# A change to a kernel

A Trainium2 kernel in raw Bass. Each change is traced through the code before it is run; then its result is given, and at the end why.

## The inputs

From the reference program:

~~~python
kernel_name = 'mk_metaformer_d1_conv_nchw256_r4_f9a9d7'
~~~

The reference program's inputs, by name, type and shape:

~~~text
x: float32 [8, 64, 32, 32]
L0_conv_w_in: float32 [16, 64]
L0_conv_w_out: float32 [64, 16]
L0_conv_bin_weights: float32 [16, 8, 3]
L0_ffn_gate_w: float32 [64, 16]
L0_ffn_gate_b: float32 [16]
L0_ffn_w1: float32 [16, 64, 128]
L0_ffn_w2: float32 [16, 64, 128]
L0_ffn_w3: float32 [16, 128, 64]
~~~

## The kernel

This version passes the check below. Parts that the changes do not touch are left out, as marked.

~~~python
from contextlib import ExitStack
import numpy as np
import concourse.bass as bass
from concourse import mybir
F32 = mybir.dt.float32
F16 = mybir.dt.float16
BF16 = mybir.dt.bfloat16
ALU = mybir.AluOpType
ACT = mybir.ActivationFunctionType
AX_X = mybir.AxisListType.X
B, C, H, W = 8, 64, 32, 32
M = 16
N_ANGLES, RADIUS_WIDTH, OVERLAP = 8, 8, 1.5
N_RADII = max(H // 2, W // 2) // RADIUS_WIDTH + 1
AR = N_ANGLES * N_RADII
E, HID = 16, 128
P = 128
G = B // 2
PIX = H * W
COLS = G * PIX
BLK = 512
NBLK = COLS // BLK
QUADS, KT, QPIX = 4, 2, PIX // 4
CHUNKS = 16
TOK = COLS * 2 // CHUNKS
SUB = TOK // P
TILES = CHUNKS * SUB
HT = TILES // 2
BT = TILES // NBLK
PTILES = TILES // 2
TOKW = P + 2 * M + 2
EPS_CONV_LN, EPS_FFN_LN, EPS_MAG = 1e-6, 1e-5, 1e-8
SQRT_MIN = 2.0 ** -116
WSCALE = 64.0
HSCALE = 8.0
FAR = 1e30
MEANS_AT = 4
EXP_AT = 6
DPARTS = 3
DROWS = DPARTS * 2 * E
LO_LAG, DOWN_LAG = 1, 4
SLOTS = 4
FIN_AT = DOWN_LAG + 3
def first_chunk(c):
    return isinstance(c, int) and c == 0
def wait_past(eng, semaphore, value):
    if not isinstance(value, int) or value > 0:
        eng.wait_ge(semaphore, value)
def over_chunks(eng, chunk):
    chunk(0)
    with eng.Fori(1, CHUNKS) as c:
        chunk(c)
def before(c, e, lag):
    if e >= lag:
        return c, e - lag
    return None if first_chunk(c) else (c - 1, e - lag + E)
def hartley_tables():
    xy = np.arange(QPIX)
# ... lines 59 to 69 left out
    tile = lambda t: np.ascontiguousarray(t.reshape(KT, P, 4, QPIX).transpose(1, 0, 2, 3).reshape(P, -1).astype(np.float32))
    return tile(fwd), tile(neg), tile(inv)
def bin_table():
    f = np.float32
    y = np.arange(H, dtype=f)[:, None] - f(H // 2)
    x = np.arange(W, dtype=f)[None, :] - f(W // 2)
    r = np.sqrt(y * y + x * x)
    theta = (np.arctan2(y, x) + f(np.pi)) % f(np.pi)
    ridx = np.clip(np.floor(r / f(RADIUS_WIDTH)).astype(np.int32), 0, N_RADII - 1)
    delta = np.pi / N_ANGLES
    half = OVERLAP * delta / 2.0
# ... lines 81 to 91 left out
def constant_tile():
    eye = np.eye(P)
    mean = np.kron(np.eye(2), np.full((C, C), 1.0 / C))
    rev = np.broadcast_to((E - np.arange(E))[None, :, None], (P, E, HT)).reshape(P, -1)
    merge = np.zeros((2, C, 2, 2, C))
    for h in range(2):
        merge[:, np.arange(C), h, h, np.arange(C)] = 1
    return np.ascontiguousarray(np.concatenate([eye, eye - mean, mean, merge.reshape(P, 2 * P), rev], 1).astype(np.float32))
def selector_table():
    sel = np.tile(np.eye(E), (DPARTS * 2, 1))[:, :, None]
    return np.ascontiguousarray(np.broadcast_to(sel, (DROWS, E, P)).reshape(DROWS, -1).astype(np.float32))
def build(nc, x, w_in, w_out, bin_w, gate_w, gate_b, w1, w2, w3, t_const, t_fwd, t_neg, t_inv, t_bins, t_sel, out):
    ctx = ExitStack()
    with ctx:
        def sb(name, shape, dt=F32):
            return ctx.enter_context(nc.sbuf_tensor(name, shape, dt))
        def sem(name):
            return ctx.enter_context(nc.semaphore(name))
# ... lines 110 to 136 left out
        w1_raw = sb("w1_raw", [P, E, HID])
# ... lines 138 to 144 left out
        sel = sb("sel", [DROWS, E, P], BF16)
        xs = sb("xs", [P, COLS])
        scratch = sb("scratch", [P, 4, 2, BLK])
        xq = scratch[:, :, :, :].rearrange("p a b n -> p (a b n)")
        ct = sb("ct", [P, PTILES, TOKW])
        ssq1, std1, rstd1, rstd1_1 = (sb(n, [P, TILES]) for n in ("ssq1", "std1", "rstd1", "rstd1_1"))
# ... lines 151 to 157 left out
        mag = sb("mag", [P, 2, BLK])
        rmag, unit, unit1, zed = (scratch[:, k, :, :] for k in range(4))
        filt = sb("filt", [P, 4, QPIX])
        enh = sb("enh", [P, 4, QPIX])
# ... lines 162 to 171 left out
        top = sb("top", [P, 2, HT], BF16)
        gap, ratio, total = (sb(n, [P, 2, HT]) for n in ("gap", "ratio", "total"))
        wt = sb("wt", [P, 2, 2, HT])
        wt_parts = sb("wt_parts", [P, 2, DPARTS, 2, HT], BF16)
        disp_parts = w23_raw[:, :].bitcast(BF16).rearrange("p (k a b e t) -> p k a b e t", k=2, a=DPARTS, b=2, e=E)
        gated = fold1[:, :, :, :].rearrange("p a b n -> p a (b n)")
        both = [t[:, k, :] for t in (pw, pwc) for k in range(2)]
        hid = power[:, :, :, :].rearrange("p a b n -> p (a b) n")
        hid_hi, hid_lo = (t[:, :, :].rearrange("p a n -> p (a n)").bitcast(F16).rearrange("p (k n) -> p k n", k=SLOTS)
                          for t in (filt, enh))
        ffn_hi, ffn_lo = sb("ffn_hi", [P, TOK], F16), sb("ffn_lo", [P, TOK], F16)
        res = sb("res", [P, 2 * P])
        bank = [ctx.enter_context(nc.psum_tensor(f"bank{i}", [P, BLK], F32)) for i in range(6)]
        sums = ctx.enter_context(nc.psum_tensor("sums", [P, 2, BLK], F32))
        bank += [sums[:, k, :] for k in range(2)]
        def sum_bank(c):
            return bank[6 + c % 2] if isinstance(c, int) else sums[:, bass.ds(c % 2, 1), :].rearrange("p o n -> p (o n)")
        in_win, in_wout, in_bw, in_cst, in_gate = (sem(n) for n in ("in_win", "in_wout", "in_bw", "in_cst", "in_gate"))
        in_x = [sem(f"in_x{n}") for n in range(NBLK)]
        in_fwd, in_neg, in_inv, in_bins = sem("in_fwd"), sem("in_neg"), sem("in_inv"), sem("in_bins")
        in_w1, in_w2, in_w3 = sem("in_w1"), sem("in_w2"), sem("in_w3")
        zeroed, eps_set = sem("zeroed"), sem("eps_set")
        dve_own, pool_own = sem("dve_own"), sem("pool_own")
        id16_set, bw_set = sem("id16_set"), sem("bw_set")
        wraw_done, whi_done, wsplit = sem("wraw_done"), sem("whi_done"), sem("wsplit")
        gate_set = sem("gate_set")
        in_rev, rev_set, in_centre, centre_set, wide_set, w_ps, w_set = (sem(n) for n in ("in_rev", "rev_set", "in_centre", "centre_set", "wide_set", "w_ps", "w_set"))
        xq_done, ct_ps, sq_done, ct_done, ssq1_done, std1_done, rstd1_done, rstd1_1_done, base_done = (
            sem(n) for n in ("xq_done", "ct_ps", "sq_done", "ct_done", "ssq1_done", "std1_done", "rstd1_done",
                             "rstd1_1_done", "base_done"))
        fold_done, dft_done, gain_done = (sem(n) for n in ("fold_done", "dft_done", "gain_done"))
        pow_a, pow_sum, ln_done, mag_done, filt_done, filt_tp, filt_to, inv_done = (
            sem(n) for n in ("pow_a", "pow_sum", "ln_done", "mag_done", "filt_done", "filt_tp", "filt_to", "inv_done"))
        even_out, enh_done, means_ps, mean1_done, x1t_done, x1_ps, x1_done = (sem(n) for n in ("even_out", "enh_done", "means_ps", "mean1_done", "x1t_done", "x1_ps", "x1_done"))
        cen_ps, cen_done, censq_done, ssq_done, stdt_done, rstdt_done = (
            sem(n) for n in ("cen_ps", "cen_done", "censq_done", "ssq_done", "stdt_done", "rstdt_done"))
        tok_done, hi_done, lo_done, xp_ps, xp_done = (sem(n) for n in ("tok_done", "hi_done", "lo_done", "xp_ps", "xp_done"))
        in_sel, sel_set, dt_ps, dt_even, dt_odd = (sem(n) for n in ("in_sel", "sel_set", "dt_ps", "dt_even", "dt_odd"))
        lg_done, lg_out, gap_done, ratio_done, disp_done = (sem(n) for n in ("lg_done", "lg_out", "gap_done", "ratio_done", "disp_done"))
        h1_done, h2_done, bcast_done, silu_done, both_done, hid_done, hidhi_done, hidlo_done = (
            sem(n) for n in ("h1_done", "h2_done", "bcast_done", "silu_done", "both_done", "hid_done", "hidhi_done",
                             "hidlo_done"))
        down_done, ffnhi_done, ffn_done, fin_done, res_done, stored = (
            sem(n) for n in ("down_done", "ffnhi_done", "ffn_done", "fin_done", "res_done", "stored"))
        x_v = x.rearrange("(g h) c a b -> (h c) g (a b)", h=2)
        out_v = out.rearrange("(g h) c a b -> (h c) g (a b)", h=2)
        x_img = xs[:, :].rearrange("p (n k x q y) -> p n k q x y", n=NBLK, k=KT, q=2, y=16)
        ct_cen = ct[:, :, 0:P].rearrange("p u (h c) -> p u h c", h=2)
        weight_parts = ((w1_raw[:, :, :], w1_hi[:, :, :], w1_lo[:, :, :]), (w2_raw, w2_hi[:, :, :], w2_lo[:, :, :]),
                        (w3_raw, w3_parts[:, :, 0, :], w3_parts[:, :, 1, :]))
        def mean_cols(t):
            return t.rearrange("p (h c) -> p h c", h=2)[:, :, 0]
        def per_tile(t, width):
            return t.rearrange("p (u h) -> p u h", h=2).unsqueeze(3).to_broadcast([P, t.shape[-1] // 2, 2, width])
        block = ctx.enter_context(nc.Block())
        @block.sync
        def _(sp):
            sp.dma_start(cst[:, P:3 * P], t_const[:, P:3 * P]).then_inc(in_centre, 16)
            for n in range(NBLK):
                if n == 2:
                    sp.dma_start(cst[:, 0:P], t_const[:, 0:P]).then_inc(in_cst, 16)
                    sp.dma_start(cst[:, 3 * P:5 * P], t_const[:, 3 * P:5 * P]).then_inc(in_cst, 16)
                sp.dma_start(xs[:, n * BLK:(n + 1) * BLK], x_v[:, n // 2, (n % 2) * BLK:(n % 2 + 1) * BLK]).then_inc(in_x[n], 16)
            sp.dma_start(fwd, t_fwd.rearrange("p (k c n) -> p k c n", k=KT, c=4)).then_inc(in_fwd, 16)
            sp.dma_start(neg, t_neg.rearrange("p (k c n) -> p k c n", k=KT, c=4)).then_inc(in_neg, 16)
            sp.dma_start(bins, t_bins).then_inc(in_bins, 16)
            for n, (w, raw) in enumerate(((w1, w1_raw), (w2, w2_raw))):
                for h in range(2):
                    sp.dma_start(raw[h * C:(h + 1) * C, :, :], w).then_inc((in_w1, in_w2)[n], 16)
            sp.dma_start(inv, t_inv.rearrange("p (k c n) -> p k c n", k=KT, c=4)).then_inc(in_inv, 16)
            sp.dma_start(w3_raw, w3).then_inc(in_w3, 16)
            sp.dma_start(rev_raw[:, :], t_const[:, 5 * P:]).then_inc(in_rev, 16)
            for h in range(2):
                sp.dma_start(gate_raw[h * C:(h + 1) * C, :], gate_w).then_inc(in_gate, 16)
            sp.dma_start(gate_b_all[:, :], gate_b.rearrange("(o e) -> o e", o=1).to_broadcast([P, E])).then_inc(in_gate, 16)
            sp.wait_ge(wsplit, 1)
            sp.dma_start(sel_raw, t_sel.rearrange("p (e n) -> p e n", e=E)).then_inc(in_sel, 16)
            def store(c):
                sp.wait_ge(res_done, c + 2)
                g, q = c // (PIX // (2 * P)), c % (PIX // (2 * P))
                dst = out_v[:, bass.ds(g, 1), bass.ds(q * (2 * P), 2 * P)].rearrange("p o n -> p (o n)")
                sp.dma_start(dst, res[:, :]).then_inc(stored, 16)
            with sp.Fori(0, CHUNKS) as c:
                store(c)
            sp.wait_ge(stored, 16 * CHUNKS)
        @block.scalar
        def _(act):
            def load_table(func):
                nc.scalar.activation(warm[:, :], eps_conv[:, :], func)
            act.wait_ge(eps_set, 2)
            act.wait_ge(zeroed, 1)
            for h in range(2):
                act.dma_start(w_in_bd[h * C:(h + 1) * C, h * M:(h + 1) * M], w_in).then_inc(in_win, 16)
            load_table(ACT.Sqrt)
            def squares(n):
                if n >= 2:
                    act.wait_ge(ssq1_done, n - 1)
                for k in range(2):
                    act.wait_ge(ct_ps, 2 * n + k + 1)
                    nc.scalar.activation(cen_sq[:, n % 2, k * 2 * P:(k + 1) * 2 * P].rearrange("p (u n) -> p u n", u=2),
                                         bank[(2 * n + k) % 6][:, 0:2 * TOKW].rearrange("p (u n) -> p u n", u=2)[:, :, 0:P],
                                         ACT.Square).then_inc(sq_done, 1)
            for n in range(NBLK):
                act.wait_ge(in_x[n], 16)
                for k in range(KT):
                    last = nc.scalar.copy(xq[:, (2 * n + k) * 2 * P:(2 * n + k + 1) * 2 * P].rearrange("p (q x y) -> p q x y", q=2, y=16),
                                          x_img[:, n, k, :, :, :])
                last.then_inc(xq_done, 1)
                if n == 0:
                    act.wait_ge(w_ps, 1)
                    nc.scalar.copy(cw[:, P:P + 2 * M], bank[7][:, 0:2 * M]).then_inc(w_set, 1)
                else:
                    squares(n - 1)
            squares(NBLK - 1)
            act.wait_ge(ssq1_done, NBLK)
            nc.scalar.activation(std1[:, :], ssq1[:, :], ACT.Sqrt, bias=eps_conv[:, :], scale=1.0 / C).then_inc(std1_done, 1)
            act.wait_ge(w_ps, 2)
            nc.scalar.copy(w_outs[:, :], bank[7][:, 0:P])
            for g in range(G):
                rows = slice(2 * M * g, 2 * M * (g + 1))
                last = nc.scalar.copy(w_mean[rows, g, :], mean_cols(bank[7][rows, P:2 * P]))
            last.then_inc(w_set, 1)
            def high_weights(n):
                raw, hi, _ = weight_parts[n]
                act.wait_ge((in_w1, in_w2, in_w3)[n], (32, 32, 16)[n])
                nc.scalar.activation(raw, raw, ACT.Copy, scale=WSCALE).then_inc(wraw_done, 1)
                act.wait_ge(wraw_done, n + 1)
                nc.scalar.copy(hi, raw).then_inc(whi_done, 1)
            high_weights(0)
            load_table(ACT.Ln)
            def powers(k):
                act.wait_ge(dft_done, k + 1)
                nc.scalar.activation(power[:, k, 0, :], bank[k][:, :], ACT.Square)
                nc.scalar.activation(power[:, k, 1, :], bank[2 + k][:, :], ACT.Square).then_inc(pow_a, 1)
            def log_power(k):
                act.wait_ge(pow_sum, k + 1)
                nc.scalar.activation(mag[:, k, :], pwc[:, k, :], ACT.Ln, scale=0.5).then_inc(ln_done, 1)
            def inverse_magnitude(k):
                act.wait_ge(ln_done, k + 1)
                nc.scalar.activation(rmag[:, k, :], mag[:, k, :], ACT.Exp, scale=-0.5).then_inc(mag_done, 1)
# ... lines 312 to 319 left out
            for k in range(2):
                act.wait_ge(filt_tp, k + 1)
                nc.scalar.copy(filt_t[:, 2 * k:2 * k + 2, :, :], bank[4 + k][:, :].rearrange("p (c k n) -> p c k n", c=2, k=KT)).then_inc(filt_to, 1)
                if k == 0:
                    act.wait_ge(in_sel, 16)
                    nc.scalar.copy(sel[:, :, :], sel_raw).then_inc(sel_set, 1)
            load_table(ACT.Sqrt)
            act.wait_ge(inv_done, 1)
            nc.scalar.copy(half_b[:, :], bank[0][:, :]).then_inc(even_out, 1)
            def high(n):
                act.wait_ge(tok_done, n + 1)
                if n >= 2:
                    act.wait_ge(xp_ps, n - 1)
                nc.scalar.copy(parts[:, n % 2, :, 0, :], tok[:, n % 2, :, :]).then_inc(hi_done, 1)
            def transposed_out(n):
                act.wait_ge(xp_ps, n + 1)
                nc.scalar.copy(xp[:, 2 * n:2 * n + 2, :].rearrange("p c n -> p (c n)"),
                               bank[4 + n % 2][:, :].bitcast(F16)).then_inc(xp_done, 1)
            for n in range(NBLK + 3):
                if n < NBLK:
                    act.wait_ge(cen_done, n + 1)
                    if n >= 2:
                        act.wait_ge(ssq_done, n - 1)
                    nc.scalar.activation(cen_sq[:, n % 2, :].rearrange("p (u n) -> p u n", u=4), ct[:, 4 * n:4 * n + 4, 0:P],
                                         ACT.Square).then_inc(censq_done, 1)
                if 1 <= n <= NBLK:
                    cols = slice(BT * (n - 1), BT * n)
                    act.wait_ge(ssq_done, n)
                    nc.scalar.activation(std_t[:, cols], ssq[:, cols], ACT.Sqrt, bias=eps_ffn[:, :], scale=1.0 / C).then_inc(stdt_done, 1)
                if 2 <= n < NBLK + 2:
                    high(n - 2)
                if n >= 3:
                    transposed_out(n - 3)
            def x1_out(n):
                act.wait_ge(x1_ps, n + 1)
                nc.scalar.copy(xs[:, n * BLK:(n + 1) * BLK], bank[n % 4][:, :]).then_inc(x1_done, 1)
            def gap_exponential(k):
                act.wait_ge(gap_done, k + 1)
                nc.scalar.activation(ratio[:, k, :], gap[:, k, :], ACT.Exp).then_inc(ratio_done, 1)
            def weights_out(n):
                act.wait_ge(dt_ps, n + 1)
                nc.scalar.copy(dt[:, 2 * n:2 * n + 2, :].rearrange("p c n -> p (c n)"),
                               bank[4 + n % 4][0:DROWS, :].bitcast(BF16)).then_inc(dt_odd, 1)
            load_table(ACT.Exp)
            gap_exponential(0)
            for n in range(EXP_AT):
                x1_out(n)
            gap_exponential(1)
            for n in range(EXP_AT, NBLK):
                x1_out(n)
            load_table(ACT.Silu)
            for n in range(1, CHUNKS // 2, 2):
                weights_out(n)
            def high_part(c, e):
                n = E * c + e
                act.wait_ge(hid_done, n + 1)
                wait_past(act, down_done, n - SLOTS + 1)
                nc.scalar.copy(hid_hi[:, e % SLOTS, :], hid[:, e % SLOTS, :]).then_inc(hidhi_done, 1)
            def chunk_sum(c):
                act.wait_ge(down_done, E * (c + 1))
                wait_past(act, fin_done, c)
                nc.scalar.activation(ffn_hi[:, :], sum_bank(c), ACT.Copy, scale=1.0 / (WSCALE * HSCALE)).then_inc(ffnhi_done, 1)
            def chunk(c):
                for e in range(E):
                    n = E * c + e
                    act.wait_ge(h1_done, n + 1)
                    wait_past(act, both_done, n - 1)
                    nc.scalar.activation(gated[:, e % 2, :], bank[e % 2][:, :], ACT.Silu, scale=1.0 / WSCALE).then_inc(silu_done, 1)
                    if ce := before(c, e, LO_LAG):
                        high_part(*ce)
                    if e == DOWN_LAG and not first_chunk(c):
                        chunk_sum(c - 1)
            over_chunks(act, chunk)
            for e in range(E - LO_LAG, E):
                high_part(CHUNKS - 1, e)
            chunk_sum(CHUNKS - 1)
        @block.tensor
        def _(pe):
            pe.wait_ge(in_centre, 16)
            pe.wait_ge(in_win, 16 * 2)
            nc.tensor.matmul(bank[7][:, 0:2 * M], centre, w_in_bd[:, :], start=True, stop=True).then_inc(w_ps, 1)
            pe.wait_ge(centre_set, 1)
            pe.wait_ge(w_set, 1)
            for m in range(PTILES // 2):
# ... lines 404 to 406 left out
                for k in range(2):
                    col = (2 * m + k) * P
                    last = nc.tensor.matmul(bank[m % 6][:, k * TOKW:(k + 1) * TOKW], xq[:, col:col + P], cw[:, :], start=True, stop=True)
                last.then_inc(ct_ps, 1)
            pe.wait_ge(wide_set, 1)
            pe.wait_ge(w_set, 1)
            nc.tensor.matmul(bank[7][:, 0:2 * P], w_out_all[:, :], cst[:, P:3 * P], start=True, stop=True).then_inc(w_ps, 1)
            pe.wait_ge(bw_set, 1)
            pe.wait_ge(in_bins, 16)
            pe.wait_ge(w_set, 2)
            for k in range(2):
                last = nc.tensor.matmul(bank[6 + k][:, :], bw_cols[:, :, :].rearrange("a b m -> a (b m)"),
                                        bins[:, k * BLK:(k + 1) * BLK], start=True, stop=True)
            last.then_inc(gain_done, 1)
            pe.wait_ge(in_fwd, 16)
# ... lines 422 to 449 left out
            def project_back(n):
                g, qx = n // 2, n % 2
                rows = slice(2 * M * g, 2 * M * (g + 1))
                pe.wait_ge(enh_done, qx + 1)
                if n >= 3:
                    pe.wait_ge(cen_done, n - 2)
                for u in range(4):
                    kt, qy = u // 2, u % 2
                    last = nc.tensor.matmul(bank[n % 3][:, u * P:(u + 1) * P], enh[rows, 2 * qx + qy, kt * P:(kt + 1) * P],
                                            w_outs[rows, :], start=True, stop=True)
                last.then_inc(cen_ps, 1)
            def transpose_parts(n):
                pe.wait_ge(lo_done, n + 1)
                if n >= 2:
                    pe.wait_ge(xp_done, n - 1)
                for s in range(BT):
                    last = nc.tensor.transpose(bank[4 + n % 2][:, :].bitcast(F16)[:, s * P:(s + 1) * P],
                                               parts[:, n % 2, s, :, :].rearrange("p a c -> p (a c)"), ident16[:, :])
                last.then_inc(xp_ps, 1)
            def logits(n):
                pe.wait_ge(xp_done, n + 1)
                for t in range(BT * n, BT * (n + 1)):
                    c, s = t // SUB, t % SUB
                    dst = bank[6 + t * E // BLK][:, t * E % BLK:t * E % BLK + E]
                    lhs = xp[:, c, s * P:(s + 1) * P]
                    nc.tensor.matmul(dst, lhs, gate_hi[:, :], start=True, stop=False)
                    last = nc.tensor.matmul(dst, lhs, gate_lo[:, :], start=False, stop=True)
                last.then_inc(lg_done, 1)
            for n in range(3):
                project_back(n)
            pe.wait_ge(id16_set, 1)
            pe.wait_ge(gate_set, 1)
            for n in range(NBLK):
                if n + 3 < NBLK:
                    project_back(n + 3)
                transpose_parts(n)
                if n >= 1:
                    logits(n - 1)
                if n == MEANS_AT:
                    for u in range(PIX // P):
                        qx, kt, qy = u // 4, u // 2 % 2, u % 2
                        last = nc.tensor.matmul(bank[3][:, u * B:(u + 1) * B], enh[:, 2 * qx + qy, kt * P:(kt + 1) * P],
                                         w_mean[:, :, :].rearrange("p g h -> p (g h)"), start=True, stop=True)
                    last.then_inc(means_ps, 1)
            logits(NBLK - 1)
            def transpose_weights(k):
                pe.wait_ge(disp_done, k + 1)
                for n in range(4 * k, 4 * k + 4):
                    if n >= 4:
                        pe.wait_ge((dt_even, dt_odd)[n % 2], n // 2 - 1)
                    if n == 3:
                        pe.wait_ge(lg_out, 2)
                    for s in range(2 * SUB):
                        last = nc.tensor.transpose(bank[4 + n % 4][0:DROWS, :].bitcast(BF16)[:, s * P:(s + 1) * P],
                                                   disp_parts[:, k, :, :, :, 2 * SUB * (n % 4) + s].rearrange("p a b e -> p (a b e)"),
                                                   identb[:, :])
                    last.then_inc(dt_ps, 1)
            for n in range(NBLK):
                pe.wait_ge(x1t_done, n + 1)
                if n == 3:
                    pe.wait_ge(mean1_done, 1)
                if n >= 4:
                    pe.wait_ge(x1_done, n - 3)
                for u in range(4):
                    last = nc.tensor.transpose(bank[n % 4][:, u * P:(u + 1) * P], ct[:, 4 * n + u, 0:P], ident)
                last.then_inc(x1_ps, 1)
            for k in range(2):
                transpose_weights(k)
            pe.wait_ge(wsplit, 3)
            pe.wait_ge(sel_set, 1)
            pe.wait_ge(dt_even, CHUNKS // 4)
            pe.wait_ge(dt_odd, CHUNKS // 4)
            def down(c, e, step=None):
                n = E * c + e
                pe.wait_ge(hidhi_done, n + 1)
                if e == 0:
                    wait_past(pe, res_done, c)
                lhs = w3_parts[:, e, :, :].rearrange("p a c -> p (a c)")
                nc.tensor.matmul(sum_bank(c), lhs, hid_hi[:, e % SLOTS, :], start=(e == 0), stop=False)
                pe.wait_ge(hidlo_done, n + 1)
                if step is not None:
                    wait_past(pe, hid_done, step - 1)
                nc.tensor.matmul(sum_bank(c), lhs, hid_lo[:, e % SLOTS, :], start=False, stop=(e == E - 1)).then_inc(down_done, 1)
            def merge_parts(c):
                pe.wait_ge(ffn_done, c + 1)
                for h in range(2):
                    for part in (ffn_hi, ffn_lo):
                        cols = part[:, :].rearrange("p (j h n) -> p j h n", h=2, n=P)[:, :, h, :]
                        last = nc.tensor.matmul(sum_bank(c)[:, 0:2 * P], merge16[:, h, :], cols,
                                                start=(h == 0 and part is ffn_hi), stop=(h == 1 and part is ffn_lo))
                last.then_inc(fin_done, 1)
            def chunk(c):
                tokens = xp[:, bass.ds(c, 1), :].rearrange("p o n -> p (o n)")
                weights = dt[:, bass.ds(c, 1), :].rearrange("p o n -> p (o n)")
                for e in range(E):
                    n = E * c + e
                    wait_past(pe, silu_done, n - 1)
                    nc.tensor.matmul(bank[e % 2][:, :], w1_hi[:, e, :], tokens, start=True, stop=False)
                    nc.tensor.matmul(bank[e % 2][:, :], w1_lo[:, e, :], tokens, start=False, stop=True).then_inc(h1_done, 1)
                    wait_past(pe, both_done, n - 1)
                    nc.tensor.matmul(bank[2 + e % 2][:, :], w2_hi[:, e, :], tokens, start=True, stop=False)
                    nc.tensor.matmul(bank[2 + e % 2][:, :], w2_lo[:, e, :], tokens, start=False, stop=True).then_inc(h2_done, 1)
                    if ce := before(c, e, DOWN_LAG):
                        down(*ce, step=n)
                    else:
                        wait_past(pe, hid_done, n - 1)
                    nc.tensor.matmul(bank[4 + e % 2][:, :], sel[:, e, :], weights, start=True, stop=True).then_inc(bcast_done, 1)
                    if e == FIN_AT and not first_chunk(c):
                        merge_parts(c - 1)
            over_chunks(pe, chunk)
            for e in range(E - DOWN_LAG, E):
                down(CHUNKS - 1, e)
            merge_parts(CHUNKS - 1)
        @block.vector
        def _(dve):
            own = [0]
            def step(ins):
                own[0] += 1
                ins.then_inc(dve_own, 1)
                dve.wait_ge(dve_own, own[0])
# ... lines 570 to 586 left out
            nc.vector.tensor_copy(w_out_all[:, :].rearrange("p (g m) -> p g m", g=G),
                                  w_out_bd[:, :].unsqueeze(1).to_broadcast([P, G, 2 * M])).then_inc(wide_set, 1)
            dve.wait_ge(in_bw, 16)
            nc.vector.tensor_copy(bw_cols[:, :, :], bw_rows[:, :].unsqueeze(1).to_broadcast([AR, B, M])).then_inc(bw_set, 1)
            dve.wait_ge(in_cst, 16 * 2)
            nc.vector.tensor_copy(ident16[:, :], ident)
# ... lines 593 to 599 left out
            def over_columns(out_tile):
                pairs = out_tile.rearrange("p (a b) n -> p a b n", a=2)
                nc.vector.tensor_tensor(pairs[:, :, 0, :], fold1[:, :, 0, :], fold1[:, :, 1, :], ALU.add)
                return nc.vector.tensor_tensor(pairs[:, :, 1, :], fold1[:, :, 0, :], fold1[:, :, 1, :], ALU.subtract)
# ... lines 604 to 610 left out
            def power_sum(k):
                dve.wait_ge(pow_a, k + 1)
                step(nc.vector.tensor_tensor(pw[:, k, :], power[:, k, 0, :], power[:, k, 1, :], ALU.add))
                nc.vector.tensor_scalar(pwc[:, k, :], pw[:, k, :], 2 * SQRT_MIN, None, ALU.max).then_inc(pow_sum, 1)
            def apply_filter(k):
                dve.wait_ge(mag_done, k + 1)
                step(nc.vector.tensor_tensor(unit[:, k, :], bank[k][:, :], rmag[:, k, :], ALU.mult))
                step(nc.vector.scalar_tensor_tensor(unit1[:, k, :], pw[:, k, :], 0.0, unit[:, k, :], ALU.is_equal, ALU.add))
                step(nc.vector.scalar_tensor_tensor(zed[:, k, :], unit1[:, k, :], EPS_MAG, bank[k][:, :], ALU.mult, ALU.add))
                nc.vector.tensor_tensor(filt[:, 2 * k:2 * k + 2, :].rearrange("p c n -> p (c n)"), zed[:, k, :], bank[6 + k][:, :],
                                        ALU.mult).then_inc(filt_done, 1)
            for k in range(2):
                power_sum(k)
# ... lines 624 to 636 left out
            for n in range(NBLK + 2):
# ... lines 638 to 646 left out
                if n >= 2:
# ... lines 648 to 653 left out
                    nc.vector.tensor_tensor(tok[:, b % 2, :, :].rearrange("p (u h) c -> p u h c", h=2), ct_cen[:, 4 * b:4 * b + 4, :, :],
                                            per_tile(rstd_t[:, BT * b:BT * (b + 1)], C), ALU.mult).then_inc(tok_done, 1)
            dve.wait_ge(means_ps, 1)
            nc.vector.tensor_tensor(mean1[:, :].rearrange("p (g u h) -> p g u h", g=G, h=2),
                                    bank[3][:, 0:TILES].rearrange("p (u g h) -> p g u h", g=G, h=2),
                                    ct[:, :, P + 2 * M:TOKW].rearrange("p (g u) h -> p g u h", g=G), ALU.add).then_inc(mean1_done, 1)
            def route(k):
                def over_experts(t):
                    return t[:, k, :].unsqueeze(1).to_broadcast([P, E, HT])
                def largest_of(t, largest):
                    return nc.vector.tensor_reduce(largest[:, k, :], t[:, k, :, :].rearrange("p e t -> p t e"), AX_X, ALU.max)
                def first_of(onehot, logit, largest):
                    step(nc.vector.tensor_tensor(cand[:, k, :, :], logit[:, k, :, :], over_experts(largest), ALU.is_equal))
                    step(nc.vector.tensor_tensor(cand[:, k, :, :], cand[:, k, :, :], rev_iota[:, :, :], ALU.mult))
                    step(largest_of(cand, top))
                    step(nc.vector.tensor_tensor(onehot, cand[:, k, :, :], over_experts(top), ALU.is_equal))
                dve.wait_ge(lg_done, (k + 1) * NBLK // 2)
                nc.vector.scalar_tensor_tensor(lg[:, k, :, :], bank[6 + k][:, :].rearrange("p (t e) -> p e t", e=E), 1.0 / WSCALE,
                                               gate_b_all[:, :].unsqueeze(2).to_broadcast([P, E, HT]), ALU.mult, ALU.add).then_inc(lg_out, 1)
                dve.wait_ge(lg_out, k + 1)
                step(largest_of(lg, m1))
                first_of(chosen[:, k, 0, :, :], lg, m1)
                step(nc.vector.scalar_tensor_tensor(lg2[:, k, :, :], chosen[:, k, 0, :, :], -FAR, lg[:, k, :, :], ALU.mult, ALU.add))
                step(largest_of(lg2, m2))
                nc.vector.tensor_tensor(gap[:, k, :], m2[:, k, :], m1[:, k, :], ALU.subtract).then_inc(gap_done, 1)
                first_of(chosen[:, k, 1, :, :], lg2, m2)
                dve.wait_ge(ratio_done, k + 1)
                step(nc.vector.tensor_scalar(total[:, k, :], ratio[:, k, :], 1.0, WSCALE / HSCALE, ALU.add, ALU.mult))
                step(nc.vector.reciprocal(wt[:, k, 0, :], total[:, k, :]))
                step(nc.vector.tensor_tensor(wt[:, k, 1, :], wt[:, k, 0, :], ratio[:, k, :], ALU.mult))
                parts_of = [wt_parts[:, k, part, :, :] for part in range(DPARTS)]
                step(nc.vector.tensor_copy(parts_of[0], wt[:, k, :, :]))
                step(nc.vector.tensor_tensor(wt[:, k, :, :], wt[:, k, :, :], parts_of[0], ALU.subtract))
                step(nc.vector.tensor_copy(parts_of[1], wt[:, k, :, :]))
                step(nc.vector.tensor_tensor(parts_of[2], wt[:, k, :, :], parts_of[1], ALU.subtract))
                if k == 0:
                    dve.wait_ge(wsplit, 3)
                for choice in range(2):
                    for part in range(DPARTS):
                        last = nc.vector.tensor_tensor(disp_parts[:, k, part, choice, :, :], chosen[:, k, choice, :, :],
                                                       wt_parts[:, k, part, choice, :].unsqueeze(1).to_broadcast([P, E, HT]), ALU.mult)
                last.then_inc(disp_done, 1)
            def weights_out(n):
                dve.wait_ge(dt_ps, n + 1)
                nc.vector.tensor_copy(dt[:, 2 * n:2 * n + 2, :].rearrange("p c n -> p (c n)"),
                                      bank[4 + n % 4][0:DROWS, :].bitcast(BF16)).then_inc(dt_even, 1)
            route(0)
            route(1)
            for n in range(0, CHUNKS // 2, 2):
                weights_out(n)
            def weigh(c, e):
                n = E * c + e
                dve.wait_ge(bcast_done, n + 1)
                dve.wait_ge(both_done, n + 1)
                wait_past(dve, hidlo_done, n - SLOTS + 1)
                nc.vector.tensor_tensor(hid[:, e % SLOTS, :], bank[4 + e % 2][:, :], both[e % SLOTS], ALU.mult).then_inc(hid_done, 1)
            def sum_low_part(c):
                dve.wait_ge(ffnhi_done, c + 1)
                nc.vector.scalar_tensor_tensor(ffn_lo[:, :], sum_bank(c), 1.0 / (WSCALE * HSCALE), ffn_hi[:, :],
                                               ALU.mult, ALU.subtract).then_inc(ffn_done, 1)
            def result(c):
                dve.wait_ge(fin_done, c + 1)
                wait_past(dve, stored, 16 * c)
                quads, x1 = (t.rearrange("p (q x y) -> p q x y", q=2, y=16)
                             for t in (sum_bank(c)[:, 0:2 * P], xs[:, bass.ds(2 * P * c, 2 * P)]))
                nc.vector.tensor_tensor(res[:, :].rearrange("p (x q y) -> p q x y", q=2, y=16), quads, x1, ALU.add).then_inc(res_done, 1)
            def chunk(c):
                for e in range(E):
                    n = E * c + e
                    if ce := before(c, e, 1):
                        weigh(*ce)
                    dve.wait_ge(silu_done, n + 1)
                    dve.wait_ge(h2_done, n + 1)
                    wait_past(dve, hid_done, n - SLOTS + 1)
                    nc.vector.tensor_tensor(both[e % SLOTS], bank[2 + e % 2][:, :], gated[:, e % 2, :], ALU.mult).then_inc(both_done, 1)
                    if e == DOWN_LAG + 1 and not first_chunk(c):
                        sum_low_part(c - 1)
                    if e == FIN_AT + 1 and not first_chunk(c):
                        result(c - 1)
            over_chunks(dve, chunk)
            weigh(CHUNKS - 1, E - 1)
            sum_low_part(CHUNKS - 1)
            result(CHUNKS - 1)
        @block.gpsimd
        def _(pool):
# ... lines 739 to 742 left out
            pool.wait_ge(rstd1_done, 1)
            nc.gpsimd.tensor_scalar(rstd1_1[:, :], rstd1[:, :], 1.0, None, ALU.add).then_inc(rstd1_1_done, 1)
            pool.wait_ge(rstd1_1_done, 1)
            for n in range(NBLK):
                nc.gpsimd.tensor_tensor(ct_cen[:, 4 * n:4 * n + 4, :, :], ct_cen[:, 4 * n:4 * n + 4, :, :],
                                        per_tile(rstd1_1[:, BT * n:BT * (n + 1)], C), ALU.mult).then_inc(base_done, 1)
            pool.wait_ge(in_gate, 16 * 3)
            nc.gpsimd.tensor_scalar(gate_raw[:, :], gate_raw[:, :], WSCALE, None, ALU.mult).then_inc(pool_own, 1)
            pool.wait_ge(pool_own, 1)
            nc.gpsimd.tensor_copy(gate_hi[:, :], gate_raw[:, :]).then_inc(pool_own, 1)
# ... lines 753 to 768 left out
            def low_part(c, e):
                n = E * c + e
                pool.wait_ge(hidhi_done, n + 1)
                wait_past(pool, down_done, n - SLOTS + 1)
                nc.gpsimd.tensor_tensor(hid_lo[:, e % SLOTS, :], hid[:, e % SLOTS, :], hid_hi[:, e % SLOTS, :],
                                        ALU.subtract).then_inc(hidlo_done, 1)
            def chunk(c):
                for e in range(E):
                    low_part(c, e)
            over_chunks(pool, chunk)
_INS = ["x", "L0_conv_w_in", "L0_conv_w_out", "L0_conv_bin_weights", "L0_ffn_gate_w", "L0_ffn_gate_b",
        "L0_ffn_w1", "L0_ffn_w2", "L0_ffn_w3"]
def kernel(**inputs):
# ... lines 782 to 792 left out
    for name, a in list(laid_out.items()) + list(tables.items()):
        a = np.ascontiguousarray(a)
        arrays[f"in_{name}"] = a
        args.append(nc.dram_tensor(f"in_{name}", a.shape, mybir.dt.from_np(a.dtype), kind="ExternalInput").ap())
    args.append(nc.dram_tensor("out", (B, C, H, W), F32, kind="ExternalOutput").ap())
# ... lines 798 to 801 left out
~~~

## The check

Each version is built for the chip and then run in the instruction-level simulator with its race detector on. The run must end, and the outputs must be finite and agree with the reference within bounds. A version can fail by a data race, a semaphore race, a deadlock, NaN or inf, wrong values, a read of memory that it has not written, or a refusal by the build. The simulator fills memory that was never written with NaN and refuses most reads of bytes that still belong to an earlier tile.

## Change 1, to the kernel above

~~~diff
--- before.py
+++ after.py
@@ -40,6 +40,7 @@
 DROWS = DPARTS * 2 * E
 LO_LAG, DOWN_LAG = 1, 4
 SLOTS = 4
+WROWS = E // 2
 FIN_AT = DOWN_LAG + 3
 def first_chunk(c):
     return isinstance(c, int) and c == 0
@@ -181,9 +182,14 @@
                           for t in (filt, enh))
         ffn_hi, ffn_lo = sb("ffn_hi", [P, TOK], F16), sb("ffn_lo", [P, TOK], F16)
         res = sb("res", [P, 2 * P])
+        rows_dram = nc.dram_tensor("weight_rows", (CHUNKS, WROWS, TOK), F32).ap()
+        row_slots = w1_raw[0:WROWS, :, :].rearrange("p e n -> p (e n)").rearrange("p (k n) -> p k n", n=TOK)
+        wide = scratch[:, :, :, :].rearrange("p a b n -> p (a b) n")
         bank = [ctx.enter_context(nc.psum_tensor(f"bank{i}", [P, BLK], F32)) for i in range(6)]
         sums = ctx.enter_context(nc.psum_tensor("sums", [P, 2, BLK], F32))
         bank += [sums[:, k, :] for k in range(2)]
+        def weights_bank(c, e):
+            return bank[4 + (e % 2 if first_chunk(c) else e // 2 % 2)]
         def sum_bank(c):
             return bank[6 + c % 2] if isinstance(c, int) else sums[:, bass.ds(c % 2, 1), :].rearrange("p o n -> p (o n)")
         in_win, in_wout, in_bw, in_cst, in_gate = (sem(n) for n in ("in_win", "in_wout", "in_bw", "in_cst", "in_gate"))
@@ -206,8 +212,9 @@
         cen_ps, cen_done, censq_done, ssq_done, stdt_done, rstdt_done = (
             sem(n) for n in ("cen_ps", "cen_done", "censq_done", "ssq_done", "stdt_done", "rstdt_done"))
         tok_done, hi_done, lo_done, xp_ps, xp_done = (sem(n) for n in ("tok_done", "hi_done", "lo_done", "xp_ps", "xp_done"))
-        in_sel, sel_set, dt_ps, dt_even, dt_odd = (sem(n) for n in ("in_sel", "sel_set", "dt_ps", "dt_even", "dt_odd"))
+        in_sel, sel_set, dt_ps, dt_act, dt_dve = (sem(n) for n in ("in_sel", "sel_set", "dt_ps", "dt_act", "dt_dve"))
         lg_done, lg_out, gap_done, ratio_done, disp_done = (sem(n) for n in ("lg_done", "lg_out", "gap_done", "ratio_done", "disp_done"))
+        row_ps, row_out, row_stored, wide_a, wide_b = (sem(n) for n in ("row_ps", "row_out", "row_stored", "wide_a", "wide_b"))
         h1_done, h2_done, bcast_done, silu_done, both_done, hid_done, hidhi_done, hidlo_done = (
             sem(n) for n in ("h1_done", "h2_done", "bcast_done", "silu_done", "both_done", "hid_done", "hidhi_done",
                              "hidlo_done"))
@@ -246,12 +253,34 @@
             sp.dma_start(gate_b_all[:, :], gate_b.rearrange("(o e) -> o e", o=1).to_broadcast([P, E])).then_inc(in_gate, 16)
             sp.wait_ge(wsplit, 1)
             sp.dma_start(sel_raw, t_sel.rearrange("p (e n) -> p e n", e=E)).then_inc(in_sel, 16)
+            def store_row(c):
+                sp.wait_ge(row_out, c)
+                sp.dma_start(rows_dram[c, :, :], row_slots[:, c % SLOTS, :]).then_inc(row_stored, 16)
+            def load_wide(c, h):
+                half = slice(h * WROWS // 2, (h + 1) * WROWS // 2)
+                src = rows_dram[bass.ds(c, 1), half, :].to_broadcast([P, WROWS // 2, TOK])
+                sp.dma_start(wide[:, half, :], src).then_inc((wide_a, wide_b)[h], 16)
             def store(c):
                 sp.wait_ge(res_done, c + 2)
                 g, q = c // (PIX // (2 * P)), c % (PIX // (2 * P))
                 dst = out_v[:, bass.ds(g, 1), bass.ds(q * (2 * P), 2 * P)].rearrange("p o n -> p (o n)")
                 sp.dma_start(dst, res[:, :]).then_inc(stored, 16)
-            with sp.Fori(0, CHUNKS) as c:
+            for c in range(1, CHUNKS // 2):
+                store_row(c)
+            sp.wait_ge(row_stored, 16)
+            sp.wait_ge(disp_done, 2)
+            for h in range(2):
+                load_wide(1, h)
+            for c in range(CHUNKS // 2, CHUNKS):
+                store_row(c)
+            sp.wait_ge(row_stored, 16 * (CHUNKS - 1))
+            with sp.Fori(1, CHUNKS - 1) as c:
+                sp.wait_ge(hid_done, E * c + E // 2)
+                load_wide(c + 1, 0)
+                store(c - 1)
+                sp.wait_ge(hid_done, E * c + E - 1)
+                load_wide(c + 1, 1)
+            for c in range(CHUNKS - 2, CHUNKS):
                 store(c)
             sp.wait_ge(stored, 16 * CHUNKS)
         @block.scalar
@@ -359,16 +388,26 @@
             def weights_out(n):
                 act.wait_ge(dt_ps, n + 1)
                 nc.scalar.copy(dt[:, 2 * n:2 * n + 2, :].rearrange("p c n -> p (c n)"),
-                               bank[4 + n % 4][0:DROWS, :].bitcast(BF16)).then_inc(dt_odd, 1)
+                               bank[4 + n % 4][0:DROWS, :].bitcast(BF16)).then_inc(dt_act, 1)
+            def row(c):
+                act.wait_ge(row_ps, c)
+                if c > SLOTS:
+                    act.wait_ge(row_stored, 16 * (c - SLOTS))
+                src = bank[(c - 1) % 4] if c < CHUNKS // 2 else bank[7]
+                nc.scalar.copy(row_slots[:, c % SLOTS, :], src[0:WROWS, :]).then_inc(row_out, 1)
             load_table(ACT.Exp)
             gap_exponential(0)
             for n in range(EXP_AT):
                 x1_out(n)
+            for n in range(CHUNKS // 4):
+                weights_out(n)
             gap_exponential(1)
             for n in range(EXP_AT, NBLK):
                 x1_out(n)
+            for c in range(1, CHUNKS // 2):
+                row(c)
             load_table(ACT.Silu)
-            for n in range(1, CHUNKS // 2, 2):
+            for n in range(CHUNKS // 4 + 1, CHUNKS // 2, 2):
                 weights_out(n)
             def high_part(c, e):
                 n = E * c + e
@@ -387,6 +426,8 @@
                     nc.scalar.activation(gated[:, e % 2, :], bank[e % 2][:, :], ACT.Silu, scale=1.0 / WSCALE).then_inc(silu_done, 1)
                     if ce := before(c, e, LO_LAG):
                         high_part(*ce)
+                    if first_chunk(c) and e < CHUNKS // 2:
+                        row(CHUNKS // 2 + e)
                     if e == DOWN_LAG and not first_chunk(c):
                         chunk_sum(c - 1)
             over_chunks(act, chunk)
@@ -496,7 +537,7 @@
                 pe.wait_ge(disp_done, k + 1)
                 for n in range(4 * k, 4 * k + 4):
                     if n >= 4:
-                        pe.wait_ge((dt_even, dt_odd)[n % 2], n // 2 - 1)
+                        pe.wait_ge(dt_act, n - 3)
                     if n == 3:
                         pe.wait_ge(lg_out, 2)
                     for s in range(2 * SUB):
@@ -513,12 +554,21 @@
                 for u in range(4):
                     last = nc.tensor.transpose(bank[n % 4][:, u * P:(u + 1) * P], ct[:, 4 * n + u, 0:P], ident)
                 last.then_inc(x1_ps, 1)
-            for k in range(2):
-                transpose_weights(k)
+            def weight_row(c, dst):
+                nc.tensor.matmul(dst[0:WROWS, :], sel[:, 0:E:2, 0], dt[:, c, :], start=True, stop=True).then_inc(row_ps, 1)
+            transpose_weights(0)
+            pe.wait_ge(sel_set, 1)
+            pe.wait_ge(x1_done, NBLK)
+            pe.wait_ge(dt_act, CHUNKS // 4)
+            for c in range(1, CHUNKS // 2):
+                if c > 4:
+                    pe.wait_ge(row_out, c - 4)
+                weight_row(c, bank[(c - 1) % 4])
+            transpose_weights(1)
             pe.wait_ge(wsplit, 3)
-            pe.wait_ge(sel_set, 1)
-            pe.wait_ge(dt_even, CHUNKS // 4)
-            pe.wait_ge(dt_odd, CHUNKS // 4)
+            pe.wait_ge(dt_act, CHUNKS // 4 + CHUNKS // 8)
+            pe.wait_ge(dt_dve, CHUNKS // 8)
+            pe.wait_ge(row_out, CHUNKS // 2 - 1)
             def down(c, e, step=None):
                 n = E * c + e
                 pe.wait_ge(hidhi_done, n + 1)
@@ -549,11 +599,17 @@
                     wait_past(pe, both_done, n - 1)
                     nc.tensor.matmul(bank[2 + e % 2][:, :], w2_hi[:, e, :], tokens, start=True, stop=False)
                     nc.tensor.matmul(bank[2 + e % 2][:, :], w2_lo[:, e, :], tokens, start=False, stop=True).then_inc(h2_done, 1)
+                    by_dma = e % 2 == 0 and not first_chunk(c)
                     if ce := before(c, e, DOWN_LAG):
-                        down(*ce, step=n)
+                        down(*ce, step=None if by_dma else n)
                     else:
                         wait_past(pe, hid_done, n - 1)
-                    nc.tensor.matmul(bank[4 + e % 2][:, :], sel[:, e, :], weights, start=True, stop=True).then_inc(bcast_done, 1)
+                    if not by_dma:
+                        nc.tensor.matmul(weights_bank(c, e)[:, :], sel[:, e, :], weights, start=True, stop=True).then_inc(bcast_done, 1)
+                    if first_chunk(c) and e < CHUNKS // 2:
+                        other = CHUNKS // 2 + e
+                        pe.wait_ge(row_out, other - 1)
+                        weight_row(other, bank[7])
                     if e == FIN_AT and not first_chunk(c):
                         merge_parts(c - 1)
             over_chunks(pe, chunk)
@@ -696,17 +752,22 @@
             def weights_out(n):
                 dve.wait_ge(dt_ps, n + 1)
                 nc.vector.tensor_copy(dt[:, 2 * n:2 * n + 2, :].rearrange("p c n -> p (c n)"),
-                                      bank[4 + n % 4][0:DROWS, :].bitcast(BF16)).then_inc(dt_even, 1)
+                                      bank[4 + n % 4][0:DROWS, :].bitcast(BF16)).then_inc(dt_dve, 1)
             route(0)
             route(1)
-            for n in range(0, CHUNKS // 2, 2):
+            for n in range(CHUNKS // 4, CHUNKS // 2, 2):
                 weights_out(n)
             def weigh(c, e):
                 n = E * c + e
-                dve.wait_ge(bcast_done, n + 1)
+                if first_chunk(c) or e % 2:
+                    dve.wait_ge(bcast_done, n + 1 if first_chunk(c) else E + (c - 1) * (E // 2) + e // 2 + 1)
+                    weights = weights_bank(c, e)[:, :]
+                else:
+                    dve.wait_ge((wide_a, wide_b)[e * 2 // E], 16 * c)
+                    weights = wide[:, e // 2, :]
                 dve.wait_ge(both_done, n + 1)
                 wait_past(dve, hidlo_done, n - SLOTS + 1)
-                nc.vector.tensor_tensor(hid[:, e % SLOTS, :], bank[4 + e % 2][:, :], both[e % SLOTS], ALU.mult).then_inc(hid_done, 1)
+                nc.vector.tensor_tensor(hid[:, e % SLOTS, :], weights, both[e % SLOTS], ALU.mult).then_inc(hid_done, 1)
             def sum_low_part(c):
                 dve.wait_ge(ffnhi_done, c + 1)
                 nc.vector.scalar_tensor_tensor(ffn_lo[:, :], sum_bank(c), 1.0 / (WSCALE * HSCALE), ffn_hi[:, :],
~~~

### Trace

1. The diff in order, contents only.
 - Constants: `WROWS = E // 2` = 8.
 - Buffers: DRAM tensor `rows_dram` [16, 8, 512] F32. `row_slots` is a view of `w1_raw[0:8]` as four slots of 512 floats. `wide` is a view of `scratch` as [128, 8, 512]. `weights_bank` picks bank 4 or 5.
 - Semaphores: `dt_even`/`dt_odd` become `dt_dve`/`dt_act`; `row_ps`, `row_out`, `row_stored`, `wide_a`, `wide_b` are new.
 - SP: `store_row`, `load_wide`, and a new loop around `store`.
 - ACT: `weights_out(0..3)` moves ahead of `gap_exponential(1)`; rows 1..7 come before Silu and rows 8..15 inside chunk 0; `weights_out(5)` and `(7)` stay.
 - PE: `weight_row` into banks 0..3, then bank 7; the broadcast matmul is dropped for even e after chunk 0, together with its `hid_done` wait.
 - DVE: `weights_out(4)` and `(6)`; `weigh` reads either PSUM or `wide`.

2. Shapes of the row matmul. `sel[:, 0:E:2, 0]` is K=96 by M=8 BF16, `dt[:, c, :]` is 96 by 512 BF16, and the output `dst[0:8, :]` is 512 fp32, exactly one bank. Row j sums the six parts for expert 2j, which is what a broadcast matmul yields on every partition. Layout: TOK = 4096*2/16 = 512, and four slots fill the 2048 floats of `w1_raw`. No new SBUF is allocated.

3. Does `row_slots` overwrite live data? The `sel_raw` load is gated by `wsplit` >= 1, and ACT reads it before `sel_set`. PE waits `sel_set` before `weight_row`, and ACT's `row` waits `row_ps`. So even if `sel_raw` shares those bytes (its line is left out), its read precedes `row(1)`. `w1_raw` itself was split before `wsplit` 1. Nothing live is lost.

4. Does `wide` overwrite live scratch? The `xq`, `rmag`, `unit` and `zed` users come before the load: DVE applies the filters before `route`, and `load_wide` waits `disp_done` >= 2. No printed later user remains.

5. Dispatch transposes. `transpose_weights(0)` uses banks 4..7 for n=0..3, and n=3 waits `lg_out` 2 for bank 7. ACT empties all four, so `dt_act` = 4. For n=4..7 the wait `dt_act >= n - 3` is 1..4, matching the reader of n-4. Final totals are `dt_act` 6 and `dt_dve` 2, equal to 4+2 and 2 in the waits. Columns 0..7 of `dt` come from n=0..3, so rows 1..7 have their data.
 Does moving ACT's four copies make a cycle? `weights_out(3)` needs `lg_out` 2, which DVE gives at the start of `route(1)`, after `route(0)` was served by `gap_exponential(0)`. `gap_exponential(1)` comes after that and DVE waits for it only later. No cycle.

6. Row banks. Rows 1..4 go to banks 0..3 after `x1_done` 8. Row 5 goes to bank 0 after `row_out` 1, row 7 to bank 2 after `row_out` 3. Chunk 0 starts after `row_out` 7. Row 8 goes to bank 7 after `dt_act` 6, which covers `weights_out(7)`; each next row waits `row_out >= other - 1`. Row 15 is read on ACT ahead of `high_part(1, 0)`, whose `hidhi_done` gates the first `down` of chunk 1 into bank 7.

7. Chunk 0 as a possible hang. PE at e waits `row_out` 7+e, which ACT gives in iteration e-1 after `high_part(e-2)`. That needs `hid_done` e-1, and DVE gives it from the broadcast of e-2. ACT also needs `row_stored` 16*(4+e), and SP issues those stores after `disp_done` 2. Everything points backwards, so it advances.

8. Broadcast banks and counts. Chunk 0 makes 16 increments, later chunks 8. For chunk 1, e=1, DVE waits 16+0+0+1 = 17; for chunk 15, e=15 it waits 16+112+8 = 136, and the total is 16+120 = 136.
 The first Fori trip calls `weigh(c - 1, 15)` with a symbolic 0, so the other branch is used: 16 - 8 + 7 + 1 = 16, correct, and bank 5 under either formula. PE e=1 writes bank 4 after `hid_done` n-1 = 16, so `weigh(0, 14)` is finished. At e=3 the wait is 18 and bank 5's last reader was item 15. The dropped even waits only guarded a write that no longer exists.

9. `wide` in flight. For chunk c, half 0 holds e=0,2,4,6. SP reloads it at `hid_done` 16c+8, after e=7. Half 1 is reloaded at 16c+15, after e=14. DVE waits 16*c on `wide_a` or `wide_b`. Each has one DMA outstanding, because the next reload depends on a weigh that waited for the last. The trips c=1..14 load 2..15. The store loop gives 0..13, then 14 and 15: sixteen. `store(c-1)` waits `res_done` c+1, from `result(c-1)` at e=8 of chunk c, which needs neither reload for c+1. No hang.

10. `row_stored`, the shared semaphore of the row stores. Each store is `.then_inc(row_stored, 16)`, and SP issues it once `row_out` reaches c. ACT can produce rows 1..4 with no `row_stored` wait, so stores 1, 2, 3 and 4 may all be in flight. ACT then waits `row_stored >= 16` before row 5 overwrites slot 1. Is 16 necessarily store 1? The Trainium skill page "DMA: Bandwidth & Descriptors" says that the participating engines finish independently, that completion is not FIFO per issuing engine, and that two in-flight DMAs on one semaphore can satisfy an intermediate threshold before the first has landed. Increments from stores 2, 3 and 4 can therefore meet this 16. No printed line waits for store 1 before store 2 is issued.

11. The same defect elsewhere. SP issues stores up to 7 and then waits `row_stored` >= 16 before `load_wide(1, h)` reads `rows_dram[1]`. ACT's earlier 48 is equally ambiguous, since more than three stores may be out by then, so nothing names store 1. In chunk 0 the thresholds 64..176 have the same form. Only `row_stored >= 240` is a full total. Other shared DMA semaphores printed here are waited at their full total (`in_gate` 48, `in_win` 32) or kept serial (`stored`); the x loads use one each.

12. Could a store-level order rescue it? All go through the SP queue, but issue order there is not completion order, and the semaphore belongs to the whole stream. The ambiguous wait is met first at `row(5)`; the slot overwrite and the DRAM read are its consequences.

13. Forecast. Numbers, banks and progress all work out, so deadlock and wrong values look unlikely. The fault met first is the intermediate wait on `row_stored` with several stores outstanding, a semaphore race. What remains uncertain is whether the detector treats stores of one queue as ordered; if it does, the version should pass.

Verdict before the run: it fails with a semaphore race (chance of passing: 27 in 100).

### Result

The version failed with a semaphore race.

~~~text
SemaphoreRace: Activation (I-391) waits for semaphore $187 row_stored >= 16, which can be met by SP (I-79) (incremented it to 16) and also by SP (I-85) (incremented it to 64): on hardware the wait may pass after either.
~~~

## Trying a fix

Step 10 found this fault. I-391 is the Activation wait before `row(5)`; SP's I-79 is `store_row(1)`, reaching 16, and I-85 is `store_row(4)`, reaching 64. The repair needs one semaphore per row slot, also for step 11's SP waits.

~~~diff
--- before.py
+++ after.py
@@ -215,5 +215,6 @@
         in_sel, sel_set, dt_ps, dt_act, dt_dve = (sem(n) for n in ("in_sel", "sel_set", "dt_ps", "dt_act", "dt_dve"))
         lg_done, lg_out, gap_done, ratio_done, disp_done = (sem(n) for n in ("lg_done", "lg_out", "gap_done", "ratio_done", "disp_done"))
-        row_ps, row_out, row_stored, wide_a, wide_b = (sem(n) for n in ("row_ps", "row_out", "row_stored", "wide_a", "wide_b"))
+        row_ps, row_out, wide_a, wide_b = (sem(n) for n in ("row_ps", "row_out", "wide_a", "wide_b"))
+        row_stored = [sem(f"row_stored{k}") for k in range(SLOTS)]
         h1_done, h2_done, bcast_done, silu_done, both_done, hid_done, hidhi_done, hidlo_done = (
             sem(n) for n in ("h1_done", "h2_done", "bcast_done", "silu_done", "both_done", "hid_done", "hidhi_done",
@@ -256,5 +257,5 @@
             def store_row(c):
                 sp.wait_ge(row_out, c)
-                sp.dma_start(rows_dram[c, :, :], row_slots[:, c % SLOTS, :]).then_inc(row_stored, 16)
+                sp.dma_start(rows_dram[c, :, :], row_slots[:, c % SLOTS, :]).then_inc(row_stored[c % SLOTS], 16)
             def load_wide(c, h):
                 half = slice(h * WROWS // 2, (h + 1) * WROWS // 2)
@@ -268,5 +269,5 @@
             for c in range(1, CHUNKS // 2):
                 store_row(c)
-            sp.wait_ge(row_stored, 16)
+            sp.wait_ge(row_stored[1], 16)
             sp.wait_ge(disp_done, 2)
             for h in range(2):
@@ -274,5 +275,6 @@
             for c in range(CHUNKS // 2, CHUNKS):
                 store_row(c)
-            sp.wait_ge(row_stored, 16 * (CHUNKS - 1))
+            for c in range(CHUNKS - SLOTS, CHUNKS):
+                sp.wait_ge(row_stored[c % SLOTS], 16 * ((c - 1) // SLOTS + 1))
             with sp.Fori(1, CHUNKS - 1) as c:
                 sp.wait_ge(hid_done, E * c + E // 2)
@@ -393,5 +395,5 @@
                 act.wait_ge(row_ps, c)
                 if c > SLOTS:
-                    act.wait_ge(row_stored, 16 * (c - SLOTS))
+                    act.wait_ge(row_stored[c % SLOTS], 16 * ((c - 1) // SLOTS))
                 src = bank[(c - 1) % 4] if c < CHUNKS // 2 else bank[7]
                 nc.scalar.copy(row_slots[:, c % SLOTS, :], src[0:WROWS, :]).then_inc(row_out, 1)
~~~

Each slot's next store follows `row_out` of a row that ACT writes only after the previous store on that slot is complete, so every threshold names one store. The last totals are 48 for slot 0 and 64 for slots 1 to 3, fifteen stores in all. Three more semaphores fit the 256 if few are reserved. The main risk is a second fault in the later `wide` loads or broadcast banks, which the first run may not have reached; the recount finds none. Chance of passing: 82 in 100.

The patched version passed the check.

The pass confirms that one semaphore per slot removes the race, and that no second fault showed in the `wide` loads or the broadcast banks; the patched version was not run on a chip. The patch cures the fault: each wait names its own store. It gives up no overlap between slots, only three more semaphores. The five hunks were run together, so none is proven alone.

## Why change 1 failed

Engines finish a DMA independently, so increments of later stores can fill a threshold meant for an earlier one; the detector applies this, and the Trainium skill's DMA page states it. Before the change there were no row stores. The output stores are kept serial by the wait on `stored` in `result`.

SP's 16 on `row_stored[1]` is sound although store 5 shares that semaphore: store 5 is issued only after ACT saw that 16.

A chip could be harmed (not run): row 5 may overwrite a slot still being read, or `load_wide` may read a DRAM row that has not landed.

The trace in hindsight. The forecast was right. Step 10 decided it, and step 12 correctly placed the first bad wait at `row(5)`.
Step 7, "SP issues those stores after `disp_done` 2", is false for part of its range: thresholds 64 to 112 belong to stores 4 to 7, issued before that wait. Only stores 8 to 11 follow it. The progress argument survives.
Step 5, "moving ACT's four copies", is false: copies 0 and 2 were DVE's, and only 1 and 3 were ACT's. Step 1, "ACT: `weights_out(0..3)` moves ahead of `gap_exponential(1)`", has the same error.
Step 3 leaned on left-out lines for `sel_raw` and the weight split, and step 9 on one for the `res_done` offset. The doubt in step 13 is settled for this wait: the detector does not treat the increments of these stores on one queue as ordered. The patched version passed, so the progress, bank and count arguments held in the check.

To carry over. When a change adds a stream of DMAs on one semaphore, look at each wait for a DMA that its threshold does not count. If such a DMA is ordered neither after the wait nor after the increments that the threshold counts, its increments can meet the threshold, even when all the DMAs come from one queue. A semaphore per buffer slot with one DMA in flight avoids this.
